# A change to a kernel

A Trainium2 kernel in raw Bass. Each change is traced through the code before it is run; then its result is given, and at the end why.

## The inputs

The reference program's inputs, by name, type and shape:

~~~text
L0_attn_x: float32 [4, 2048, 512]
L0_attn_ln_g: float32 [512]
L0_attn_ln_b: float32 [512]
L0_attn_W_qkv: float32 [512, 1536]
L0_attn_b_qkv: float32 [1536]
L0_attn_W_gate: float32 [512, 512]
L0_attn_b_gate: float32 [512]
L0_attn_W_proj: float32 [512, 512]
L0_attn_b_proj: float32 [512]
L0_ffn_U1: float32 [512, 128]
L0_ffn_V1: float32 [128, 2048]
L0_ffn_b1: float32 [2048]
L0_ffn_U2: float32 [2048, 128]
L0_ffn_V2: float32 [128, 512]
L0_ffn_b2: float32 [512]
~~~

## The kernel

This version passes the check below.

~~~python
import concourse.bass as bass
from concourse import mybir
from contextlib import ExitStack
F32 = mybir.dt.float32
F32R = mybir.dt.float32r
ALU = mybir.AluOpType
ACT = mybir.ActivationFunctionType
AX = mybir.AxisListType
P = 128
BATCHES = 4
SEQ = 2048
DM = 512
HEAD = 32
DFF = 2048
RANK = 128
KT = DM // P
HPG = P // HEAD
FT = DFF // P
PAIRS = FT // 2
CHUNKS = BATCHES * SEQ // P
POSITIONS = SEQ // P
GROUP = 2 * P
GROUPS = CHUNKS // 2
EPS = 1e-5
NH = DM // HEAD
class Chunk:
    def __init__(self, p, off):
        self.p, self.off = p, off
        self.slot = off % 4
        self.half = off % 2
        m = 4 * p + off if isinstance(p, int) else None
        self.exists = m is None or 0 <= m < CHUNKS
        self.first = m is not None and m < BATCHES
        self.row = (p + off // 4) * P
    def done(self, per=1, i=1):
        return self.p * (4 * per) + (per * self.off + i)
    def dmas(self):
        return self.p * 16 + 16 * (self.off // 4 + 1)
class Group:
    def __init__(self, p, off):
        self.p, self.off = p, off
        g = 2 * p + off if isinstance(p, int) else None
        self.exists = g is None or 0 <= g < GROUPS
    def done(self, per=1, i=1):
        return self.p * (2 * per) + (per * self.off + i)
    def chunk(self, a):
        return Chunk(self.p, 2 * self.off + a)
def wait(eng, sem, value):
    if isinstance(value, int) and value <= 0:
        return
    eng.wait_ge(sem, value)
def steps(eng, step):
    for p in (0, 1):
        for b in range(4):
            step(p, b)
    with eng.Fori(2, POSITIONS - 1) as p:
        for b in range(4):
            step(p, b)
    for p in (POSITIONS - 1, POSITIONS):
        for b in range(4):
            step(p, b)
def block_kernel(nc, x, ln_g, ln_b, w_qkv, b_qkv, w_gate, b_gate, w_proj, b_proj,
                 u1, v1, b1, u2, v2, b2, out, carry_dram):
    ctx = ExitStack()
    with ctx:
        def sb(name, shape, dt=F32):
            return ctx.enter_context(nc.sbuf_tensor(name, shape, dt))
        def sb_over(name, over, shape, dt):
            with nc.sbuf_tensor(name, shape, F32) as first:
                pass
            return first, sb(over, shape, dt)
        def sem(name):
            return ctx.enter_context(nc.semaphore(name))
        wx_hi, wx_lo = sb("wx_hi", [P, KT, 4, DM], F32R), sb("wx_lo", [P, KT, 4, DM], F32R)
        wp_hi, wp_lo = sb("wp_hi", [P, KT, DM], F32R), sb("wp_lo", [P, KT, DM], F32R)
        u1_hi, u1_lo = sb("u1_hi", [P, KT, RANK], F32R), sb("u1_lo", [P, KT, RANK], F32R)
        v1_hi, v1_lo = sb("v1_hi", [P, FT, P], F32R), sb("v1_lo", [P, FT, P], F32R)
        u2_hi, u2_lo = sb("u2_hi", [P, FT, RANK], F32R), sb("u2_lo", [P, FT, RANK], F32R)
        v2_hi, v2_lo = sb("v2_hi", [P, DM], F32R), sb("v2_lo", [P, DM], F32R)
        GATE, KEY, QUERY, VALUE = range(4)
        bias = sb("bias", [P, 4, DM])
        bias_proj = sb("bias_proj", [P, DM])
        bias_out = sb("bias_out", [P, DM])
        cols = sb("cols", [P, FT + 2 * KT])
        b1_cols, g_cols, lnb_cols = cols[:, 0:FT], cols[:, FT:FT + KT], cols[:, FT + KT:FT + 2 * KT]
        causal_r = sb("causal", [P, P], F32R)
        causal = causal_r[:, :].bitcast(F32)
        ident = sb("ident", [P, P])
        minus_half, eps_col = sb("minus_half", [P, 1]), sb("eps_col", [P, 1])
        xs = sb("xs", [P, 4, DM])
        x1s = sb("x1s", [P, 4, DM])
        zs = sb("zs", [P, DM])
        gate = sb("gate", [P, DM])
        keys = sb("keys", [P, 2, DM])
        values = sb("values", [P, 2, DM])
        queries = sb("queries", [P, DM])
        query_t, key_hi = sb_over("query_t", "key_hi", [P, DM], F32R)
        query_t = query_t[:, :].rearrange("p (k n) -> p k n", k=KT)
        key_lo = sb("key_lo", [P, DM], F32R)
        key_sums = sb("key_sums", [P, DM])
        vector_rows = gate[0:FT + 2 * KT, 0:P]
        stats, moments = sb("stats", [P, 4, 6]), sb("moments", [P, 4, 2])
        small = sb("small", [P, 4, 6])
        stats1, moments1 = sb("stats1", [P, 6]), sb("moments1", [P, 2])
        small1 = sb("small1", [P, 2])
        gate_sum, gate_scale = sb("gate_sum", [P, 1]), sb("gate_scale", [P, 2])
        den = sb("den", [P, 3, NH])
        zt_hi, zt_lo = sb("zt_hi", [P, KT, P], F32R), sb("zt_lo", [P, KT, P], F32R)
        key_t_hi, key_t_lo = sb("key_t_hi", [P, KT, P], F32R), sb("key_t_lo", [P, KT, P], F32R)
        ot_hi, ot_lo = key_t_hi, key_t_lo
        query_bd_hi = sb("query_bd_hi", [P, KT, HPG, P], F32R)
        query_bd_lo = sb("query_bd_lo", [P, KT, HPG, P], F32R)
        state_bd = sb("state_bd", [P, 4, KT, P])
        probs = sb("probs", [P, 2, HPG * P])
        x1t_hi, x1t_lo = sb("x1t_hi", [P, KT, GROUP], F32R), sb("x1t_lo", [P, KT, GROUP], F32R)
        pt_hi, pt_lo = sb("pt_hi", [P, GROUP], F32R), sb("pt_lo", [P, GROUP], F32R)
        qt_hi, qt_lo = pt_hi, pt_lo
        h_hi = sb("h_hi", [P, 2, 2 * GROUP], F32R)
        h_full, h_lo = sb_over("h_full", "h_lo", [P, 2, 2 * GROUP], F32R)
        lnb_wide = probs[:, 0, :].rearrange("p (k n) -> p k n", k=KT)
        def bank(name):
            return ctx.enter_context(nc.psum_tensor(name, [P, DM], F32))
        ps_a = bank("ps_a")
        ps_b = bank("ps_b")
        ps_t = bank("ps_t")
        ps_c = bank("ps_c")
        ps_d = bank("ps_d")
        ps_h = [bank("ps_h0"), bank("ps_h1")]
        ps_q = bank("ps_q")
        names = """vectors_turned cols_ready stage_hi stage_lo stage_bias bias_done consts_pool state_zero query_zero
            biases vectors wide bias_ready
            x_stats x_small z_ready xb_ready tz_done zt_hi_ready zt_ready
            gate_done gate_evac gate_sig gate_scale_ready
            key_done key_steps key_ready key_hi_ready key_lo_ready
            query_done query_steps query_ready value_done value_ready
            sums_done den_steps tk_done key_t_hi_ready key_t_ready tq_done query_t_ready
            query_bd_hi_ready query_bd_ready
            scores_done probs_ready state_done state_ready ot_done ot_hi_ready ot_ready
            y_done x1_steps x1_small z1_ready x1b_ready tx_done x1t_hi_ready x1t_ready
            p_done pt_hi_ready pt_ready h_done h_full_ready h_hi_ready h_lo_ready
            qacc_done qt_hi_ready qt_ready result_done result_ready carry_in""".split()
        s = {n: sem(n) for n in names}
        x_in = [sem(f"x_in{i}") for i in range(4)]
        stored = [sem(f"stored{i}") for i in range(4)]
        carry_out = [sem(f"carry_out{i}") for i in range(4)]
        stage_in = [sem(f"stage_in{i}") for i in range(4)]
        wq_v = w_qkv.rearrange("(k p) n -> k p n", p=P)
        wg_v = w_gate.rearrange("(k p) n -> k p n", p=P)
        tiles = [(wg_v[k, :, :], wx_hi[:, k, GATE, :], wx_lo[:, k, GATE, :], None, None) for k in range(KT)]
        for group, third in ((KEY, 1), (QUERY, 0), (VALUE, 2)):
            tiles += [(wq_v[k, :, third * DM:(third + 1) * DM], wx_hi[:, k, group, :],
                       wx_lo[:, k, group, :], k, group) for k in range(KT)]
        wp_v = w_proj.rearrange("(k p) n -> k p n", p=P)
        tiles += [(wp_v[k, :, :], wp_hi[:, k, :], wp_lo[:, k, :], None, None) for k in range(KT)]
        flat = "p k n -> p (k n)"
        tiles.append((u1.rearrange("(k p) n -> p k n", p=P), u1_hi[:, :, :].rearrange(flat),
                      u1_lo[:, :, :].rearrange(flat), None, None))
        for i in range(FT // 4):
            four = slice(4 * i, 4 * i + 4)
            tiles.append((v1[:, i * DM:(i + 1) * DM], v1_hi[:, four, :].rearrange(flat),
                          v1_lo[:, four, :].rearrange(flat), None, None))
        for i in range(FT // 4):
            four = slice(4 * i, 4 * i + 4)
            tiles.append((u2[i * DM:(i + 1) * DM, :].rearrange("(k p) n -> p k n", p=P),
                          u2_hi[:, four, :].rearrange(flat), u2_lo[:, four, :].rearrange(flat), None, None))
        tiles.append((v2, v2_hi[:, :], v2_lo[:, :], None, None))
        with_bias = [t for t, tile in enumerate(tiles) if tile[4] is not None]
        bias_order = [KEY, QUERY, VALUE]
        block = ctx.enter_context(nc.Block())
        @block.sync
        def _(sp):
            def load_x(c):
                if not c.exists:
                    return
                wait(sp, s["x1_steps"], Chunk(c.p, c.off - 4).done(3, 1))
                sp.dma_start(xs[:, c.slot, :], x[c.slot, bass.ds(c.row, P), :]).then_inc(x_in[c.slot], 16)
            def store(c):
                sp.wait_ge(s["result_ready"], c.done())
                sp.dma_start(out[c.slot, bass.ds(c.row, P), :], x1s[:, c.slot, :]).then_inc(stored[c.slot], 16)
            at = 0
            for v, k in ((b1, FT), (ln_g, KT), (ln_b, KT)):
                sp.dma_start(vector_rows[at:at + k, :], v.rearrange("(k p) -> k p", p=P))\
                    .then_inc(s["vectors"], 16)
                at += k
            for t, (src, _, _, _, _) in enumerate(tiles):
                slot = x1s[:, t % 4, :]
                if t >= 4:
                    sp.wait_ge(s["stage_lo"], t - 3)
                    used = sum(w <= t - 4 for w in with_bias)
                    if used:
                        sp.wait_ge(s["stage_bias"], used)
                dst = slot if len(src.shape) == 2 else slot.rearrange("p (k n) -> p k n", k=src.shape[1])
                sp.dma_start(dst, src).then_inc(stage_in[t % 4], 16)
                if t < 3:
                    load_x(Chunk(0, t))
            def step(p, b):
                if b % 2:
                    g = Group(p, (b - 5) // 2)
                    for a in range(2):
                        if g.exists:
                            store(g.chunk(a))
                c = Chunk(p, b)
                if c.exists:
                    sp.wait_ge(s["den_steps"], c.done(6, 2))
                    sp.dma_start(carry_dram[c.slot:c.slot + 1, :], key_sums[P - 1:P, :])\
                        .then_inc(carry_out[c.slot], 16)
                after = Chunk(p, b + 1)
                if after.exists and not after.first:
                    sp.wait_ge(carry_out[c.slot], c.dmas())
                    sp.dma_start(key_sums[:, :], carry_dram[after.slot:after.slot + 1, :].broadcast_to([P, DM]))\
                        .then_inc(s["carry_in"], 16)
                load_x(Chunk(p, b + 3))
            steps(sp, step)
            for i in range(4):
                sp.wait_ge(stored[i], 16 * POSITIONS)
                sp.wait_ge(carry_out[i], 16 * POSITIONS)
        @block.gpsimd
        def _(pool):
            E = nc.gpsimd
            E.memset(causal, 1.0).then_inc(s["consts_pool"], 1)
            E.memset(ident[:, :], 0.0).then_inc(s["consts_pool"], 1)
            E.memset(minus_half[:, :], -0.5).then_inc(s["consts_pool"], 1)
            E.memset(eps_col[:, :], EPS).then_inc(s["consts_pool"], 1)
            E.memset(probs[:, 0, :], 1.0).then_inc(s["consts_pool"], 1)
            pool.wait_ge(s["consts_pool"], 5)
            E.affine_select(out=causal_r[:, :], in_=causal, compare_op=ALU.is_ge, fill=0.0, base=0,
                            pattern=[[1, P]], channel_multiplier=-1).then_inc(s["consts_pool"], 1)
            E.affine_select(out=ident[:, :], in_=ident[:, :], compare_op=ALU.not_equal, fill=1.0, base=0,
                            pattern=[[-1, P]], channel_multiplier=1).then_inc(s["consts_pool"], 1)
            pool.wait_ge(s["cols_ready"], 1)
            for k in range(KT):
                E.tensor_scalar(lnb_wide[:, k, :], lnb_wide[:, k, :], lnb_cols[:, k:k + 1], 0.0,
                                ALU.mult, ALU.add).then_inc(s["wide"], 1)
            def tiny(out_, a, b, op, sem_):
                E.tensor_tensor(out_, a, b, op).then_inc(sem_, 1)
            def small_stats(c):
                if not c.exists:
                    return
                var, r, done = moments[:, c.slot, 1:2], small[:, c.slot, :], s["x_small"]
                pool.wait_ge(s["x_stats"], c.done(2, 2))
                wait(pool, s["value_ready"], Chunk(c.p, c.off - 4).done())
                tiny(r[:, 0:1], var, eps_col[:, :], ALU.add, done)
                pool.wait_ge(done, c.done(6, 1))
                tiny(r[:, 1:2], r[:, 0:1], minus_half[:, :], ALU.pow, done)
                pool.wait_ge(done, c.done(6, 2))
                tiny(r[:, 2:3], r[:, 1:2], r[:, 1:2], ALU.mult, done)
                pool.wait_ge(done, c.done(6, 3))
                tiny(r[:, 3:4], r[:, 2:3], var, ALU.mult, done)
                pool.wait_ge(done, c.done(6, 4))
                tiny(r[:, 5:6], r[:, 3:4], eps_col[:, :], ALU.add, done)
                pool.wait_ge(done, c.done(6, 5))
                tiny(r[:, 4:5], r[:, 5:6], minus_half[:, :], ALU.pow, done)
            def add_bias(c):
                if c.exists:
                    pool.wait_ge(s["z_ready"], c.done())
                    E.tensor_tensor(xs[:, c.slot, :], xs[:, c.slot, :], bias_proj[:, :], ALU.add)\
                        .then_inc(s["xb_ready"], 1)
            pool.wait_ge(s["consts_pool"], 7)
            small_stats(Chunk(0, 0))
            pool.wait_ge(s["biases"], 16 * 6)
            small_stats(Chunk(0, 1))
            add_bias(Chunk(0, 0))
            def h_tail(g, i):
                pool.wait_ge(s["h_hi_ready"], g.done(PAIRS, i + 1))
                E.tensor_tensor(h_lo[:, i % 2, :], h_full[:, i % 2, :], h_hi[:, i % 2, :].bitcast(F32),
                                ALU.subtract).then_inc(s["h_lo_ready"], 1)
            def step(p, b):
                n, c, d = Chunk(p, b), Chunk(p, b - 1), Chunk(p, b - 2)
                ffn = Group(p, (b - 3) // 2) if b % 2 else Group(p, (b - 4) // 2)
                pairs = range(4) if b % 2 else range(4, 8)
                if d.exists:
                    pool.wait_ge(s["z1_ready"], d.done())
                    E.tensor_tensor(x1s[:, d.slot, :], x1s[:, d.slot, :], bias_out[:, :], ALU.add)\
                        .then_inc(s["x1b_ready"], 1)
                if n.exists:
                    eps_wide = eps_col[:, :].broadcast_to([P, DM])
                    pool.wait_ge(s["key_steps"], n.done(3, 3))
                    E.tensor_tensor(keys[:, n.half, :], keys[:, n.half, :], eps_wide, ALU.add)\
                        .then_inc(s["key_ready"], 1)
                    pool.wait_ge(s["query_steps"], n.done(3, 3))
                    E.tensor_tensor(queries[:, :], queries[:, :], eps_wide, ALU.add)\
                        .then_inc(s["query_ready"], 1)
                add_bias(Chunk(p, b + 1))
                if ffn.exists:
                    h_tail(ffn, pairs[0])
                    h_tail(ffn, pairs[1])
                if n.exists:
                    pool.wait_ge(s["key_hi_ready"], n.done())
                    E.tensor_tensor(key_lo[:, :], keys[:, n.half, :], key_hi[:, :].bitcast(F32),
                                    ALU.subtract).then_inc(s["key_lo_ready"], 1)
                if ffn.exists:
                    h_tail(ffn, pairs[2])
                    h_tail(ffn, pairs[3])
                if c.exists:
                    pool.wait_ge(s["x1_steps"], c.done(3, 3))
                    wait(pool, s["z1_ready"], d.done())
                    tiny(small1[:, 0:1], moments1[:, 1:2], eps_col[:, :], ALU.add, s["x1_small"])
                    pool.wait_ge(s["x1_small"], c.done(2, 1))
                    tiny(small1[:, 1:2], small1[:, 0:1], minus_half[:, :], ALU.pow, s["x1_small"])
                small_stats(Chunk(p, b + 2))
            steps(pool, step)
        @block.scalar
        def _(act):
            E = nc.scalar
            act.dma_start(bias[:, GATE, :], b_gate.rearrange("(a n) -> a n", a=1).broadcast_to([P, DM]))\
                .then_inc(s["biases"], 16)
            b_row = b_qkv.rearrange("(a n) -> a n", a=1)
            for group, third in ((KEY, 1), (QUERY, 0), (VALUE, 2)):
                act.dma_start(bias[:, group, :], b_row[:, third * DM:(third + 1) * DM].broadcast_to([P, DM]))\
                    .then_inc(s["biases"], 16)
            act.dma_start(bias_proj[:, :], b_proj.rearrange("(a n) -> a n", a=1).broadcast_to([P, DM]))\
                .then_inc(s["biases"], 16)
            act.dma_start(bias_out[:, :], b2.rearrange("(a n) -> a n", a=1).broadcast_to([P, DM]))\
                .then_inc(s["biases"], 16)
            act.wait_ge(s["vectors_turned"], 1)
            E.activation(cols[:, :], ps_q[:, 0:FT + 2 * KT], ACT.Copy).then_inc(s["cols_ready"], 1)
            act.wait_ge(s["cols_ready"], 1)
            for t, (_, hi, _, k, _) in enumerate(tiles):
                act.wait_ge(stage_in[t % 4], 16 * (t // 4 + 1))
                scale = 1.0 if k is None else g_cols[:, k:k + 1]
                E.activation(hi, x1s[:, t % 4, :], ACT.Copy, scale=scale).then_inc(s["stage_hi"], 1)
            def z_head(c):
                if c.exists:
                    act.wait_ge(s["tz_done"], c.done())
                    E.activation(zt_hi[:, :, :].rearrange(flat), ps_t[:, :], ACT.Copy)\
                        .then_inc(s["zt_hi_ready"], 1)
            z_head(Chunk(0, 0))
            def gelu(g, i):
                act.wait_ge(s["h_done"], g.done(PAIRS, i + 1))
                for a in range(2):
                    last = E.activation(h_full[:, i % 2, a * GROUP:(a + 1) * GROUP],
                                        ps_h[i % 2][:, a * GROUP:(a + 1) * GROUP], ACT.Gelu_apprx_tanh,
                                        bias=b1_cols[:, 2 * i + a:2 * i + a + 1])
                last.then_inc(s["h_full_ready"], 1)
            def step(p, b):
                n, c, d = Chunk(p, b), Chunk(p, b - 1), Chunk(p, b - 2)
                ffn = Group(p, (b - 3) // 2) if b % 2 else Group(p, (b - 4) // 2)
                pairs = range(4) if b % 2 else range(4, 8)
                if c.exists:
                    act.wait_ge(s["tq_done"], c.done())
                    E.activation(query_t.rearrange(flat), ps_t[:, :], ACT.Copy)\
                        .then_inc(s["query_t_ready"], 1)
                if n.exists:
                    act.wait_ge(s["gate_evac"], n.done())
                    E.activation(gate[:, :], gate[:, :], ACT.Sigmoid, accum_out=gate_sum[:, :])\
                        .then_inc(s["gate_sig"], 1)
                if c.exists:
                    if c.first:
                        act.wait_ge(s["query_zero"], 2)
                    act.wait_ge(s["query_t_ready"], c.done())
                    for j in range(HPG):
                        rows = slice(HEAD * j, HEAD * (j + 1))
                        last = E.activation(query_bd_hi[rows, :, j, :], query_t[rows, :, :], ACT.Copy)
                    last.then_inc(s["query_bd_hi_ready"], 1)
                if d.exists:
                    act.wait_ge(s["tx_done"], d.done())
                    E.activation(x1t_hi[:, :, d.half * P:(d.half + 1) * P],
                                 ps_t[:, :].rearrange("p (k n) -> p k n", k=KT), ACT.Copy)\
                        .then_inc(s["x1t_hi_ready"], 1)
                if c.exists:
                    act.wait_ge(s["tk_done"], c.done())
                    E.activation(key_t_hi[:, :, :].rearrange(flat), ps_t[:, :], ACT.Copy)\
                        .then_inc(s["key_t_hi_ready"], 1)
                if b % 2 and ffn.exists:
                    act.wait_ge(s["p_done"], ffn.done())
                    E.activation(pt_hi[:, :], ps_c[:, 0:GROUP], ACT.Copy).then_inc(s["pt_hi_ready"], 1)
                if ffn.exists and b % 2 == 0:
                    gelu(ffn, pairs[0])
                if ffn.exists and b % 2:
                    gelu(ffn, pairs[0])
                if ffn.exists:
                    gelu(ffn, pairs[1])
                if n.exists:
                    act.wait_ge(s["key_ready"], n.done())
                    if c.exists:
                        act.wait_ge(s["scores_done"], c.done(KT, 1))
                        act.wait_ge(s["query_bd_ready"], c.done())
                    E.activation(key_hi[:, :], keys[:, n.half, :], ACT.Copy).then_inc(s["key_hi_ready"], 1)
                if ffn.exists:
                    gelu(ffn, pairs[2])
                if c.exists:
                    act.wait_ge(s["ot_done"], c.done())
                    E.activation(ot_hi[:, :, :].rearrange(flat), ps_b[:, :], ACT.Copy)\
                        .then_inc(s["ot_hi_ready"], 1)
                z_head(Chunk(p, b + 1))
                if ffn.exists:
                    gelu(ffn, pairs[3])
                    if b % 2 == 0:
                        act.wait_ge(s["qacc_done"], ffn.done())
                        E.activation(qt_hi[:, :], ps_q[:, 0:GROUP], ACT.Copy).then_inc(s["qt_hi_ready"], 1)
            steps(act, step)
        @block.vector
        def _(dve):
            E = nc.vector
            def x_stats_wait(c):
                if c.exists:
                    dve.wait_ge(x_in[c.slot], c.dmas())
                    wait(dve, s["x_small"], Chunk(c.p, c.off - 4).done(6, 6))
            def x_stats(c):
                if c.exists:
                    E.bn_stats(stats[:, c.slot, :], xs[:, c.slot, :]).then_inc(s["x_stats"], 1)
            def x_moments(c):
                if c.exists:
                    E.bn_aggr(moments[:, c.slot, :], stats[:, c.slot, :]).then_inc(s["x_stats"], 1)
            def x_norm(c):
                if c.exists:
                    dve.wait_ge(s["x_small"], c.done(6, 2))
                    before = Chunk(c.p, c.off - 3)
                    if before.exists:
                        dve.wait_ge(s["tx_done"], before.done())
                    E.tensor_scalar(zs[:, :], xs[:, c.slot, :], moments[:, c.slot, 0:1], small[:, c.slot, 1:2],
                                    ALU.subtract, ALU.mult).then_inc(s["z_ready"], 1)
            for half in (query_bd_hi, query_bd_lo):
                E.memset(half[:, :, :, :].rearrange("p k j n -> p (k j n)").bitcast(F32), 0.0)\
                    .then_inc(s["query_zero"], 1)
            E.memset(state_bd[:, :, :, :].rearrange("p b k n -> p (b k n)"), 0.0).then_inc(s["state_zero"], 1)
            for m in range(2):
                x_stats_wait(Chunk(0, m))
                x_stats(Chunk(0, m))
                dve.wait_ge(s["x_stats"], 2 * m + 1)
                x_moments(Chunk(0, m))
            x_norm(Chunk(0, 0))
            dve.wait_ge(s["cols_ready"], 1)
            for t, (_, hi, lo, k, _) in enumerate(tiles):
                dve.wait_ge(s["stage_hi"], t + 1)
                if k is None:
                    E.tensor_tensor(lo, x1s[:, t % 4, :], hi.bitcast(F32), ALU.subtract)\
                        .then_inc(s["stage_lo"], 1)
                else:
                    E.scalar_tensor_tensor(out=lo, in0=x1s[:, t % 4, :], scalar=g_cols[:, k:k + 1],
                                           in1=hi.bitcast(F32), op0=ALU.mult, op1=ALU.subtract)\
                        .then_inc(s["stage_lo"], 1)
            dve.wait_ge(s["biases"], 16 * 6)
            for i, group in enumerate(bias_order):
                dve.wait_ge(s["bias_done"], i + 1)
                ps = (ps_b, ps_c, ps_d)[i]
                E.tensor_tensor(bias[:, group, :], ps[:, :], bias[:, group, :], ALU.add)\
                    .then_inc(s["bias_ready"], 1)
            dve.wait_ge(s["bias_ready"], 3)
            def z_tail(c):
                if c.exists:
                    dve.wait_ge(s["zt_hi_ready"], c.done())
                    E.tensor_tensor(zt_lo[:, :, :].rearrange(flat), ps_t[:, :],
                                    zt_hi[:, :, :].rearrange(flat).bitcast(F32), ALU.subtract)\
                        .then_inc(s["zt_ready"], 1)
            z_tail(Chunk(0, 0))
            def squared_relu(n, done, chain, ps, group, dst, between=lambda: None):
                dve.wait_ge(done, n.done())
                E.scalar_tensor_tensor(out=dst, in0=ps[:, :], scalar=small[:, n.slot, 4:5],
                                       in1=bias[:, group, :], op0=ALU.mult, op1=ALU.add).then_inc(chain, 1)
                dve.wait_ge(chain, n.done(3, 1))
                E.scalar_tensor_tensor(out=dst, in0=dst, scalar=gate_scale[:, 1:2], in1=gate[:, :],
                                       op0=ALU.mult, op1=ALU.mult).then_inc(chain, 1)
                between()
                dve.wait_ge(chain, n.done(3, 2))
                E.scalar_tensor_tensor(out=dst, in0=dst, scalar=0.0, in1=dst, op0=ALU.max, op1=ALU.mult)\
                    .then_inc(chain, 1)
            def h_head(g, i):
                dve.wait_ge(s["h_full_ready"], g.done(PAIRS, i + 1))
                E.tensor_copy(h_hi[:, i % 2, :], h_full[:, i % 2, :]).then_inc(s["h_hi_ready"], 1)
            def step(p, b):
                n, c, d = Chunk(p, b), Chunk(p, b - 1), Chunk(p, b - 2)
                ffn = Group(p, (b - 3) // 2) if b % 2 else Group(p, (b - 4) // 2)
                pairs = range(4) if b % 2 else range(4, 8)
                def x1t_tail():
                    if d.exists:
                        dve.wait_ge(s["x1t_hi_ready"], d.done())
                        part = slice(d.half * P, (d.half + 1) * P)
                        E.tensor_tensor(x1t_lo[:, :, part], ps_t[:, :].rearrange("p (k n) -> p k n", k=KT),
                                        x1t_hi[:, :, part].bitcast(F32), ALU.subtract).then_inc(s["x1t_ready"], 1)
                if n.exists:
                    dve.wait_ge(s["gate_done"], n.done())
                    E.tensor_tensor(gate[:, :], ps_b[:, :], bias[:, GATE, :], ALU.add)\
                        .then_inc(s["gate_evac"], 1)
                if c.exists:
                    dve.wait_ge(s["query_bd_hi_ready"], c.done())
                    for j in range(HPG):
                        rows = slice(HEAD * j, HEAD * (j + 1))
                        last = E.tensor_tensor(query_bd_lo[rows, :, j, :], query_t[rows, :, :],
                                               query_bd_hi[rows, :, j, :].bitcast(F32), ALU.subtract)
                    last.then_inc(s["query_bd_ready"], 1)
                if n.exists:
                    dve.wait_ge(s["gate_sig"], n.done())
                    E.tensor_scalar(gate_scale[:, 0:1], gate_sum[:, :], 1.0 / DM, EPS, ALU.mult, ALU.add)\
                        .then_inc(s["gate_scale_ready"], 1)
                    dve.wait_ge(s["gate_scale_ready"], n.done(2, 1))
                    E.reciprocal(gate_scale[:, 1:2], gate_scale[:, 0:1]).then_inc(s["gate_scale_ready"], 1)
                    dve.wait_ge(s["gate_scale_ready"], n.done(2, 2))
                    dve.wait_ge(s["x_small"], n.done(6, 6))
                    squared_relu(n, s["key_done"], s["key_steps"], ps_a, KEY, keys[:, n.half, :],
                                 x1t_tail)
                else:
                    x1t_tail()
                if b % 2:
                    g = Group(p, (b - 5) // 2)
                    for a in range(2):
                        if g.exists:
                            r = g.chunk(a)
                            ps = (ps_d, ps_c)[a]
                            dve.wait_ge(s["result_done"], g.done(2, a + 1))
                            dve.wait_ge(s["x1b_ready"], r.done())
                            E.tensor_tensor(x1s[:, r.slot, :], ps[:, :], x1s[:, r.slot, :], ALU.add)\
                                .then_inc(s["result_ready"], 1)
                if n.exists:
                    if c.exists:
                        dve.wait_ge(s["tq_done"], c.done())
                    squared_relu(n, s["query_done"], s["query_steps"], ps_b, QUERY, queries[:, :])
                x_norm(Chunk(p, b + 1))
                if c.exists:
                    dve.wait_ge(s["key_t_hi_ready"], c.done())
                    E.tensor_tensor(key_t_lo[:, :, :].rearrange(flat), ps_t[:, :],
                                    key_t_hi[:, :, :].rearrange(flat).bitcast(F32), ALU.subtract)\
                        .then_inc(s["key_t_ready"], 1)
                if b % 2 and ffn.exists:
                    dve.wait_ge(s["pt_hi_ready"], ffn.done())
                    E.tensor_tensor(pt_lo[:, :], ps_c[:, 0:GROUP], pt_hi[:, :].bitcast(F32), ALU.subtract)\
                        .then_inc(s["pt_ready"], 1)
                if ffn.exists and b % 2 == 0:
                    h_head(ffn, pairs[0])
                if n.exists:
                    dve.wait_ge(s["value_done"], n.done())
                    E.scalar_tensor_tensor(out=values[:, n.half, :], in0=ps_a[:, :],
                                           scalar=small[:, n.slot, 4:5], in1=bias[:, VALUE, :],
                                           op0=ALU.mult, op1=ALU.add).then_inc(s["value_ready"], 1)
                if ffn.exists and b % 2:
                    h_head(ffn, pairs[0])
                if ffn.exists:
                    h_head(ffn, pairs[1])
                if c.exists:
                    for ft in range(KT):
                        ps = (ps_c, ps_d)[ft % 2]
                        dve.wait_ge(s["scores_done"], c.done(KT, ft + 1))
                        E.tensor_tensor(probs[:, ft % 2, :].rearrange("p (j t) -> p j t", j=HPG),
                                        ps[:, :].rearrange("p (j t) -> p j t", j=HPG),
                                        causal.unsqueeze(1).broadcast_to([P, HPG, P]), ALU.mult)\
                            .then_inc(s["probs_ready"], 1)
                        if ft == 1 and ffn.exists:
                            h_head(ffn, pairs[2])
                    dve.wait_ge(s["state_done"], c.done())
                    for j in range(HPG):
                        q = slice(HEAD * j, HEAD * (j + 1))
                        mine = state_bd[q, c.slot, :, q]
                        new = ps_c[:, :].rearrange("p (k n) -> p k n", k=KT)[q, :, q]
                        last = E.tensor_tensor(mine, new, mine, ALU.add)
                    last.then_inc(s["state_ready"], 1)
                    dve.wait_ge(s["ot_hi_ready"], c.done())
                    E.tensor_tensor(ot_lo[:, :, :].rearrange(flat), ps_b[:, :],
                                    ot_hi[:, :, :].rearrange(flat).bitcast(F32), ALU.subtract)\
                        .then_inc(s["ot_ready"], 1)
                elif ffn.exists:
                    h_head(ffn, pairs[2])
                z_tail(Chunk(p, b + 1))
                if ffn.exists:
                    h_head(ffn, pairs[3])
                if n.exists:
                    den_steps = s["den_steps"]
                    dve.wait_ge(s["sums_done"], n.done())
                    if c.exists:
                        dve.wait_ge(carry_out[c.slot], c.dmas())
                    if n.first:
                        E.tensor_copy(key_sums[:, :], ps_b[:, :]).then_inc(den_steps, 1)
                    else:
                        dve.wait_ge(s["carry_in"], Chunk(n.p, n.off - 4).done(16, 16))
                        E.tensor_tensor(key_sums[:, :], ps_b[:, :], key_sums[:, :], ALU.add).then_inc(den_steps, 1)
                    dve.wait_ge(den_steps, n.done(6, 1))
                    dve.wait_ge(s["query_ready"], n.done())
                    E.tensor_tensor(gate[:, :], key_sums[:, :], queries[:, :], ALU.mult).then_inc(den_steps, 1)
                    dve.wait_ge(den_steps, n.done(6, 2))
                    E.tensor_reduce(den[:, 0, :], gate[:, :].rearrange("p (h d) -> p h d", d=HEAD), AX.X,
                                    ALU.add).then_inc(den_steps, 1)
                    dve.wait_ge(den_steps, n.done(6, 3))
                    E.tensor_scalar(den[:, 1, :], den[:, 0, :], EPS, None, ALU.add).then_inc(den_steps, 1)
                    dve.wait_ge(den_steps, n.done(6, 4))
                    E.reciprocal(den[:, 2, :], den[:, 1, :]).then_inc(den_steps, 1)
                    dve.wait_ge(den_steps, n.done(6, 5))
                    by_head = queries[:, :].rearrange("p (h d) -> p h d", d=HEAD)
                    E.tensor_tensor(by_head, by_head, den[:, 2, :].unsqueeze(2).broadcast_to([P, NH, HEAD]),
                                    ALU.mult).then_inc(den_steps, 1)
                if c.exists:
                    dve.wait_ge(s["y_done"], c.done())
                    dve.wait_ge(s["xb_ready"], c.done())
                    before = Chunk(c.p, c.off - 4)
                    if before.exists:
                        dve.wait_ge(stored[c.slot], before.dmas())
                    E.tensor_tensor(x1s[:, c.slot, :], ps_a[:, :], xs[:, c.slot, :], ALU.add)\
                        .then_inc(s["x1_steps"], 1)
                    dve.wait_ge(s["x1_steps"], c.done(3, 1))
                    E.bn_stats(stats1[:, :], x1s[:, c.slot, :]).then_inc(s["x1_steps"], 1)
                    dve.wait_ge(s["x1_steps"], c.done(3, 2))
                    wait(dve, s["x1_small"], d.done(2, 2))
                ahead = Chunk(p, b + 2)
                x_stats_wait(ahead)
                x_stats(ahead)
                if c.exists:
                    E.bn_aggr(moments1[:, :], stats1[:, :]).then_inc(s["x1_steps"], 1)
                if ahead.exists:
                    dve.wait_ge(s["x_stats"], ahead.done(2, 1))
                if c.exists:
                    dve.wait_ge(s["x1_small"], c.done(2, 2))
                    after = Chunk(p, b + 1)
                    if after.exists:
                        dve.wait_ge(s["tz_done"], after.done())
                    elif d.exists:
                        dve.wait_ge(s["tx_done"], d.done())
                    E.tensor_scalar(zs[:, :], x1s[:, c.slot, :], moments1[:, 0:1], small1[:, 1:2],
                                    ALU.subtract, ALU.mult).then_inc(s["z1_ready"], 1)
                x_moments(ahead)
                if ffn.exists and b % 2 == 0:
                    dve.wait_ge(s["qt_hi_ready"], ffn.done())
                    E.tensor_tensor(qt_lo[:, :], ps_q[:, 0:GROUP], qt_hi[:, :].bitcast(F32), ALU.subtract)\
                        .then_inc(s["qt_ready"], 1)
            steps(dve, step)
        @block.tensor
        def _(pe):
            E = nc.tensor
            def product(ps, weights, moving, start=True, stop=True):
                last = len(weights) - 1
                for i, ((wh, wl), (mh, ml)) in enumerate(zip(weights, moving)):
                    E.matmul(ps, wh, mh, start=start and i == 0, stop=False)
                    E.matmul(ps, wh, ml, start=False, stop=False)
                    mm = E.matmul(ps, wl, mh, start=False, stop=stop and i == last)
                return mm
            def transpose4(src, done):
                for k in range(KT):
                    mm = E.transpose(ps_t[:, k * P:(k + 1) * P], src[:, k * P:(k + 1) * P], ident[:, :])
                mm.then_inc(done, 1)
            def project(group, ps, done):
                product(ps[:, :], [(zt_hi[:, k, :], zt_lo[:, k, :]) for k in range(KT)],
                        [(wx_hi[:, k, group, :], wx_lo[:, k, group, :]) for k in range(KT)]).then_inc(done, 1)
            pe.wait_ge(s["vectors"], 48)
            pe.wait_ge(s["consts_pool"], 7)
            rows = FT + 2 * KT
            E.transpose(ps_q[:, 0:rows], vector_rows, ident[0:rows, 0:rows]).then_inc(s["vectors_turned"], 1)
            pe.wait_ge(s["wide"], KT)
            for i, t in enumerate(with_bias):
                k, group = tiles[t][3], tiles[t][4]
                pe.wait_ge(stage_in[t % 4], 16 * (t // 4 + 1))
                ps = (ps_b, ps_c, ps_d)[bias_order.index(group)]
                mm = E.matmul(ps[:, :], lnb_wide[:, k, :], x1s[:, t % 4, :], start=k == 0, stop=k == KT - 1)
                mm.then_inc(s["stage_bias"], 1)
                if k == KT - 1:
                    pe.wait_ge(s["stage_bias"], i + 1)
                    E.transpose(ps_q[:, 0:P], ident[:, :], ident[:, :]).then_inc(s["bias_done"], 1)
            def tz(c):
                if not c.exists:
                    return
                pe.wait_ge(s["z_ready"], c.done())
                before = Chunk(c.p, c.off - 2)
                if before.exists:
                    pe.wait_ge(s["key_t_ready"], before.done())
                transpose4(zs, s["tz_done"])
            tz(Chunk(0, 0))
            def h_pair(g, i):
                if i == 0:
                    pe.wait_ge(s["pt_ready"], g.done())
                if i >= 2:
                    pe.wait_ge(s["h_full_ready"], g.done(PAIRS, i - 1))
                else:
                    wait(pe, s["h_full_ready"], Group(g.p, g.off - 1).done(PAIRS, PAIRS - 1 + i))
                for a in range(2):
                    j = 2 * i + a
                    mm = product(ps_h[i % 2][:, a * GROUP:(a + 1) * GROUP], [(v1_hi[:, j, :], v1_lo[:, j, :])],
                                 [(pt_hi[:, :], pt_lo[:, :])])
                mm.then_inc(s["h_done"], 1)
            def q_pair(g, i):
                pe.wait_ge(s["h_lo_ready"], g.done(PAIRS, i + 1))
                if i == 0:
                    wait(pe, s["qt_ready"], Group(g.p, g.off - 1).done())
                cols = [slice(a * GROUP, (a + 1) * GROUP) for a in range(2)]
                mm = product(ps_q[:, 0:GROUP], [(u2_hi[:, 2 * i + a, :], u2_lo[:, 2 * i + a, :]) for a in range(2)],
                             [(h_hi[:, i % 2, q], h_lo[:, i % 2, q]) for q in cols],
                             start=i == 0, stop=i == PAIRS - 1)
                if i == PAIRS - 1:
                    mm.then_inc(s["qacc_done"], 1)
            def step(p, b):
                n, c, d = Chunk(p, b), Chunk(p, b - 1), Chunk(p, b - 2)
                ffn = Group(p, (b - 3) // 2) if b % 2 else Group(p, (b - 4) // 2)
                result = Group(p, (b - 5) // 2) if b % 2 else None
                pairs = range(4) if b % 2 else range(4, 8)
                if n.exists:
                    pe.wait_ge(s["zt_ready"], n.done())
                    if c.exists:
                        pe.wait_ge(s["den_steps"], c.done(6, 1))
                    else:
                        pe.wait_ge(s["stage_lo"], len(tiles))
                        pe.wait_ge(s["bias_ready"], 3)
                    project(GATE, ps_b, s["gate_done"])
                if c.exists:
                    pe.wait_ge(s["den_steps"], c.done(6, 6))
                    if n.exists:
                        pe.wait_ge(s["zt_ready"], n.done())
                    else:
                        pe.wait_ge(s["key_t_ready"], d.done())
                    transpose4(queries, s["tq_done"])
                if n.exists:
                    if d.exists:
                        pe.wait_ge(s["x1_steps"], d.done(3, 1))
                    project(KEY, ps_a, s["key_done"])
                if d.exists:
                    pe.wait_ge(s["z1_ready"], d.done())
                    if c.exists:
                        pe.wait_ge(s["query_t_ready"], c.done())
                    else:
                        pe.wait_ge(s["key_t_ready"], d.done())
                    transpose4(zs, s["tx_done"])
                if result is not None and result.exists:
                    pe.wait_ge(s["qt_ready"], result.done())
                    for a in range(2):
                        cols = slice(a * P, (a + 1) * P)
                        ps = (ps_d, ps_c)[a]
                        before = d if d.exists else Chunk(0, CHUNKS - 1)
                        if a == 0:
                            pe.wait_ge(s["probs_ready"], before.done(KT, KT))
                        else:
                            pe.wait_ge(s["state_ready"], before.done())
                        product(ps[:, :], [(qt_hi[:, cols], qt_lo[:, cols])], [(v2_hi[:, :], v2_lo[:, :])])\
                            .then_inc(s["result_done"], 1)
                if n.exists:
                    pe.wait_ge(s["gate_evac"], n.done())
                    project(QUERY, ps_b, s["query_done"])
                if c.exists:
                    if d.exists:
                        pe.wait_ge(s["x1t_ready"], d.done())
                    else:
                        pe.wait_ge(s["query_t_ready"], c.done())
                    pe.wait_ge(s["key_ready"], c.done())
                    transpose4(keys[:, c.half, :], s["tk_done"])
                if b % 2 and ffn.exists:
                    pe.wait_ge(s["x1t_ready"], d.done())
                    pe.wait_ge(s["state_ready"], d.done())
                    if result.exists:
                        pe.wait_ge(s["result_ready"], result.chunk(1).done())
                    product(ps_c[:, 0:GROUP], [(u1_hi[:, k, :], u1_lo[:, k, :]) for k in range(KT)],
                            [(x1t_hi[:, k, :], x1t_lo[:, k, :]) for k in range(KT)]).then_inc(s["p_done"], 1)
                if ffn.exists and b % 2 == 0:
                    h_pair(ffn, pairs[0])
                if n.exists:
                    pe.wait_ge(s["key_steps"], n.done(3, 1))
                    project(VALUE, ps_a, s["value_done"])
                if ffn.exists and b % 2:
                    h_pair(ffn, pairs[0])
                if ffn.exists:
                    h_pair(ffn, pairs[1])
                if c.exists:
                    pe.wait_ge(s["query_bd_ready"], c.done())
                    pe.wait_ge(s["key_t_ready"], c.done())
                    if n.exists:
                        pe.wait_ge(s["query_steps"], n.done(3, 1))
                    else:
                        pe.wait_ge(s["den_steps"], c.done(6, 1))
                    if not c.first:
                        pe.wait_ge(s["state_ready"], Chunk(c.p, c.off - 4).done())
                        for ft in range(KT):
                            E.matmul(ps_b[:, ft * P:(ft + 1) * P], state_bd[:, c.slot, ft, :],
                                     query_t[:, ft, :], start=ft == 0, stop=False, skip_group_check=True)
                    def scores(ft):
                        ps = (ps_c, ps_d)[ft % 2]
                        if ft >= 2:
                            pe.wait_ge(s["probs_ready"], c.done(KT, ft - 1))
                        else:
                            if result is not None and result.exists:
                                pe.wait_ge(s["result_ready"], result.chunk(1 - ft).done())
                            if b % 2 and ffn.exists and ft == 0:
                                pe.wait_ge(s["pt_ready"], ffn.done())
                            if d.exists:
                                if ft == 0:
                                    pe.wait_ge(s["state_ready"], d.done())
                                else:
                                    pe.wait_ge(s["probs_ready"], d.done(KT, KT))
                        product(ps[:, :], [(key_t_hi[:, ft, :], key_t_lo[:, ft, :])],
                                [(query_bd_hi[:, ft, :, :].rearrange("p j t -> p (j t)"),
                                  query_bd_lo[:, ft, :, :].rearrange("p j t -> p (j t)"))])\
                            .then_inc(s["scores_done"], 1)
                    def mix(ft):
                        pe.wait_ge(s["probs_ready"], c.done(KT, ft + 1))
                        for j in range(HPG):
                            h = ft * HPG + j
                            mm = E.matmul(ps_b[HEAD * j:HEAD * (j + 1), ft * P:(ft + 1) * P],
                                          values[:, c.half, h * HEAD:(h + 1) * HEAD],
                                          probs[:, ft % 2, j * P:(j + 1) * P],
                                          start=c.first and ft == 0, stop=True,
                                          tile_position=(0, HEAD * j), skip_group_check=True)
                        return mm
                    scores(0)
                    scores(1)
                    pe.wait_ge(s["value_ready"], c.done())
                    mix(0)
                if ffn.exists:
                    q_pair(ffn, pairs[0])
                    h_pair(ffn, pairs[2])
                if c.exists:
                    scores(2)
                    mix(1)
                if ffn.exists:
                    q_pair(ffn, pairs[1])
                if c.exists:
                    scores(3)
                    mix(2)
                    pe.wait_ge(s["probs_ready"], c.done(KT, 3))
                    for ft in range(KT):
                        cols = slice(ft * P, (ft + 1) * P)
                        mm = E.matmul(ps_c[:, cols], keys[:, c.half, cols], values[:, c.half, cols],
                                      start=True, stop=True)
                    mm.then_inc(s["state_done"], 1)
                    mix(3).then_inc(s["ot_done"], 1)
                tz(Chunk(p, b + 1))
                if ffn.exists:
                    h_pair(ffn, pairs[3])
                    q_pair(ffn, pairs[2])
                if n.exists:
                    if c.exists:
                        pe.wait_ge(s["ot_ready"], c.done())
                    pe.wait_ge(s["key_lo_ready"], n.done())
                    E.matmul(ps_b[:, :], causal_r[:, :], key_hi[:, :], start=True, stop=False)
                    E.matmul(ps_b[:, :], causal_r[:, :], key_lo[:, :], start=False, stop=True)\
                        .then_inc(s["sums_done"], 1)
                if c.exists:
                    pe.wait_ge(s["ot_ready"], c.done())
                    if n.exists:
                        pe.wait_ge(s["value_ready"], n.done())
                    elif d.exists:
                        pe.wait_ge(s["x1_steps"], d.done(3, 1))
                    product(ps_a[:, :], [(ot_hi[:, k, :], ot_lo[:, k, :]) for k in range(KT)],
                            [(wp_hi[:, k, :], wp_lo[:, k, :]) for k in range(KT)]).then_inc(s["y_done"], 1)
                if ffn.exists:
                    q_pair(ffn, pairs[3])
            steps(pe, step)
_INS = ['L0_attn_x', 'L0_attn_ln_g', 'L0_attn_ln_b', 'L0_attn_W_qkv', 'L0_attn_b_qkv', 'L0_attn_W_gate',
        'L0_attn_b_gate', 'L0_attn_W_proj', 'L0_attn_b_proj', 'L0_ffn_U1', 'L0_ffn_V1', 'L0_ffn_b1',
        'L0_ffn_U2', 'L0_ffn_V2', 'L0_ffn_b2']
def kernel(**inputs):
    import numpy as _np
    import concourse.bacc as _bacc
    from concourse import mybir as _mybir
    from concourse.bass_utils import run_bass_kernel_spmd as _run
    nc = _bacc.Bacc("TRN2", target_bir_lowering=False, num_devices=1, dynamic_dma_scratch_size=64)
    arrays, args = {}, []
    for name in _INS:
        a = _np.ascontiguousarray(inputs[name])
        arrays[name] = a
        args.append(nc.dram_tensor(name, a.shape, _mybir.dt.from_np(a.dtype), kind="ExternalInput").ap())
    out = nc.dram_tensor("out", (BATCHES, SEQ, DM), _mybir.dt.float32, kind="ExternalOutput").ap()
    carry_dram = nc.dram_tensor("carry_rows", (BATCHES, DM), _mybir.dt.float32, kind="Internal").ap()
    block_kernel(nc, *args, out, carry_dram)
    r = _run(nc, [arrays], core_ids=[0])
    return r.results[0]["out"]
~~~

## The check

Each version is built for the chip and then run in the instruction-level simulator with its race detector on. The run must end, and the outputs must be finite and agree with the reference within bounds. A version can fail by a data race, a semaphore race, a deadlock, NaN or inf, wrong values, a read of memory that it has not written, or a refusal by the build. The simulator fills memory that was never written with NaN and refuses most reads of bytes that still belong to an earlier tile.

## Change 1, to the kernel above

~~~diff
--- before.py
+++ after.py
@@ -272,6 +272,24 @@
                     pool.wait_ge(s["z1_ready"], d.done())
                     E.tensor_tensor(x1s[:, d.slot, :], x1s[:, d.slot, :], bias_out[:, :], ALU.add)\
                         .then_inc(s["x1b_ready"], 1)
+                if c.exists:
+                    if c.first:
+                        pool.wait_ge(s["query_zero"], 2)
+                    if d.exists:
+                        pool.wait_ge(s["x1b_ready"], d.done())
+                    if Chunk(p, b + 1).exists:
+                        pool.wait_ge(s["x_small"], Chunk(p, b + 1).done(6, 6))
+                    elif n.exists:
+                        pool.wait_ge(s["x1_small"], d.done(2, 2))
+                    for j in range(HPG):
+                        rows = slice(HEAD * j, HEAD * (j + 1))
+                        pool.wait_ge(s["query_bd_hi_ready"], c.done(HPG, j + 1))
+                        if j:
+                            pool.wait_ge(s["query_bd_ready"], c.done(HPG, j))
+                        E.tensor_tensor(query_bd_lo[rows, :, j, :], query_t[rows, :, :],
+                                        query_bd_hi[rows, :, j, :].bitcast(F32), ALU.subtract)\
+                            .then_inc(s["query_bd_ready"], 1)
+                    pool.wait_ge(s["query_bd_ready"], c.done(HPG, HPG))
                 if n.exists:
                     eps_wide = eps_col[:, :].broadcast_to([P, DM])
                     pool.wait_ge(s["key_steps"], n.done(3, 3))
@@ -344,19 +362,19 @@
                     act.wait_ge(s["gate_evac"], n.done())
                     E.activation(gate[:, :], gate[:, :], ACT.Sigmoid, accum_out=gate_sum[:, :])\
                         .then_inc(s["gate_sig"], 1)
+                if d.exists:
+                    act.wait_ge(s["tx_done"], d.done())
+                    E.activation(x1t_hi[:, :, d.half * P:(d.half + 1) * P],
+                                 ps_t[:, :].rearrange("p (k n) -> p k n", k=KT), ACT.Copy)\
+                        .then_inc(s["x1t_hi_ready"], 1)
                 if c.exists:
                     if c.first:
                         act.wait_ge(s["query_zero"], 2)
                     act.wait_ge(s["query_t_ready"], c.done())
                     for j in range(HPG):
                         rows = slice(HEAD * j, HEAD * (j + 1))
-                        last = E.activation(query_bd_hi[rows, :, j, :], query_t[rows, :, :], ACT.Copy)
-                    last.then_inc(s["query_bd_hi_ready"], 1)
-                if d.exists:
-                    act.wait_ge(s["tx_done"], d.done())
-                    E.activation(x1t_hi[:, :, d.half * P:(d.half + 1) * P],
-                                 ps_t[:, :].rearrange("p (k n) -> p k n", k=KT), ACT.Copy)\
-                        .then_inc(s["x1t_hi_ready"], 1)
+                        E.activation(query_bd_hi[rows, :, j, :], query_t[rows, :, :], ACT.Copy)\
+                            .then_inc(s["query_bd_hi_ready"], 1)
                 if c.exists:
                     act.wait_ge(s["tk_done"], c.done())
                     E.activation(key_t_hi[:, :, :].rearrange(flat), ps_t[:, :], ACT.Copy)\
@@ -374,7 +392,7 @@
                     act.wait_ge(s["key_ready"], n.done())
                     if c.exists:
                         act.wait_ge(s["scores_done"], c.done(KT, 1))
-                        act.wait_ge(s["query_bd_ready"], c.done())
+                        act.wait_ge(s["query_bd_ready"], c.done(HPG, HPG))
                     E.activation(key_hi[:, :], keys[:, n.half, :], ACT.Copy).then_inc(s["key_hi_ready"], 1)
                 if ffn.exists:
                     gelu(ffn, pairs[2])
@@ -472,14 +490,6 @@
                     dve.wait_ge(s["gate_done"], n.done())
                     E.tensor_tensor(gate[:, :], ps_b[:, :], bias[:, GATE, :], ALU.add)\
                         .then_inc(s["gate_evac"], 1)
-                if c.exists:
-                    dve.wait_ge(s["query_bd_hi_ready"], c.done())
-                    for j in range(HPG):
-                        rows = slice(HEAD * j, HEAD * (j + 1))
-                        last = E.tensor_tensor(query_bd_lo[rows, :, j, :], query_t[rows, :, :],
-                                               query_bd_hi[rows, :, j, :].bitcast(F32), ALU.subtract)
-                    last.then_inc(s["query_bd_ready"], 1)
-                if n.exists:
                     dve.wait_ge(s["gate_sig"], n.done())
                     E.tensor_scalar(gate_scale[:, 0:1], gate_sum[:, :], 1.0 / DM, EPS, ALU.mult, ALU.add)\
                         .then_inc(s["gate_scale_ready"], 1)
@@ -742,7 +752,7 @@
                 if ffn.exists:
                     h_pair(ffn, pairs[1])
                 if c.exists:
-                    pe.wait_ge(s["query_bd_ready"], c.done())
+                    pe.wait_ge(s["query_bd_ready"], c.done(HPG, HPG))
                     pe.wait_ge(s["key_t_ready"], c.done())
                     if n.exists:
                         pe.wait_ge(s["query_steps"], n.done(3, 1))
~~~

### Trace

1. The diff in order.
   - Pool `step`: new block that computes `query_bd_lo` from `query_t` and `query_bd_hi`, in four parts. It waits on `query_zero`, `x1b_ready`, `x_small` or `x1_small`, and `query_bd_hi_ready`, and increments `query_bd_ready` four times per chunk.
   - Scalar `step`: the `x1t_hi` copy moves before the `query_bd_hi` copies, and each copy increments `query_bd_hi_ready`.
   - Scalar, before `key_hi`: the `query_bd_ready` target becomes `c.done(HPG, HPG)`.
   - Vector `step`: the `query_bd_lo` block goes, and two `if n.exists` bodies merge.
   - PE, before scores: target becomes `c.done(HPG, HPG)`.

2. Counts. `done(4, i)` gives `16*p + 4*off + i`. At p=0, b=1, c is chunk 0 with off 0, so the Scalar increments reach 1, 2, 3, 4 and Pool waits for 1, 2, 3, 4. At p=1, b=0, off=-1 gives 16-4+i = 13..16, chunk 3 after 12. At p=7, b=2, off=1 gives 112+4+i = 117..120, chunk 29. At p=16, b=0 the values are 253..256, chunk 63. Every wait on either semaphore now uses the factor 4: Pool, Scalar before `key_hi`, PE before scores. The old vector wait is gone. No stale per-1 target is left.

3. Can the new self-waits on Pool never be met? `x_small` for `Chunk(p, b + 1)` is incremented by `small_stats(Chunk(p, b + 2))` at the end of the previous step; at b=1 of p=0 chunk 2 was handled in step 0. At p=15, b=3, chunk 64 does not exist and n=63 does, so `x1_small` for d=61 is awaited; it was raised in step b=2, where 61 was c. At p=16, b=0 neither branch applies. `x1b_ready` for d is raised just above. All are increments of earlier Pool instructions.

4. Is there a cycle through the reordered Scalar queue? Scalar now waits `tx_done` for d before `query_bd_hi`. PE reaches that transpose after GATE n, the transpose of `queries`, KEY n (needing `x1_steps` d), then `z1_ready` d and `query_t_ready` c. The first Scalar instruction of the step gives `query_t_ready`; vector gave `z1_ready` in the previous step. None needs `query_bd_ready`. Pool waits on Scalar's four copies, then on `key_steps`; vector gets there through `gate_sig` and needs `x1t_hi_ready` in `between()`, which Scalar issues before the copies. Scalar's later wait on `key_ready` n depends on Pool, whose block depends only on copies already issued. No circle forms. In the tail, p=16, b=0, vector takes `else: x1t_tail()`, PE issues tx for 62 after `query_t_ready` 63, and the same order holds.

5. `query_t` shares bytes with `key_hi` through `sb_over`. Could Scalar overwrite them while Pool still reads? `key_hi` for n is written after `scores_done` for c and `act.wait_ge(s["query_bd_ready"], c.done(HPG, HPG))`. Value 4 for chunk 0 comes only from the j=3 part, and Pool waits for each earlier part before issuing the next, so all four reads are complete. The next `query_t` write comes after that again. When n does not exist, no later `key_hi` or `query_t` write exists. Closed.

6. Read after write for Pool: `query_t` is written by Scalar, which waits on its own `query_t_ready` before the copies; each copy's increment then covers both `query_t` and the 32 rows of `query_bd_hi` that part j reads. The increment sits on the engine instruction itself, and the Trainium skill's PSUM page says such updates fire on completion.

7. Write after read on `query_bd_lo`: PE reads it in scores of d. Does Pool order behind those without a direct wait? Pool's `query_bd_hi_ready` wait follows Scalar's wait on `tq_done` for c. PE issues that transpose after `scores(3)` of d, and the Trainium skill's TensorE page has matmuls complete in program order. The Scalar copies into `query_bd_hi` rest on the same chain. For c.first, `query_zero` at 2 also covers the vector memset of `query_bd_lo`, needed because Pool now writes over it. Pool's own rewrite in the next step follows the closing wait on `(HPG, HPG)`.

8. The GPSIMD page warns that consecutive Pool instructions do not hold the cores together. Part j touches partitions 32j..32j+31 in inputs and output alike, and every part is awaited. Nothing preceding on Pool writes these tensors. Its following neighbour adds to `keys`, separate bytes.

9. Semaphore order: four Scalar increments without waits between them, Pool waiting for intermediate values. One engine with a strict FIFO makes them, so each value names one increment. `pool.wait_ge(s["query_bd_ready"], c.done(HPG, j))` plus the final wait serialise the Pool increments of `query_bd_ready`.

10. Operand legality on Pool: `query_t` is the F32 tensor that `sb_over` returns first, `query_bd_hi` is bitcast to F32, output is F32R; `key_lo` on Pool uses the same types. All are SBUF, starting at partition 0, 32, 64 or 96, innermost runs 128. No PSUM operand.

11. What left with the vector block? Its wait implied Scalar past the `query_t` read of `ps_t`. PE's tx waits `query_t_ready` itself, and tk waits `x1t_ready` or `query_t_ready`. Vector's read of `ps_t` follows `x1t_hi_ready`, so the two readers of that bank stay apart, and PE writes it again only after `x1t_ready`. Vector's `queries` write has its own `tq_done`; `gate_scale` has `gate_sig`.

12. What left with the vector's increment? PE's state and score writes have their own waits: `query_steps` or `den_steps` for `ps_b`, `state_ready`, `probs_ready`, `result_ready` and `pt_ready` for `ps_c`/`ps_d`. `x1t_hi`, now written earlier, still follows `tx_done`, behind the previous group's `p_done` product on PE. Nothing leaned on the removed increment.

13. Weighing: no fault appeared in counts, cycles, bytes or operand rules, and the arithmetic is the same subtraction. The riskiest new access is Pool's read of `query_t` against the `key_hi` write over the same bytes; the `query_bd_ready` wait at `c.done(HPG, HPG)` in the Scalar queue closes it. The forecast is a pass.

Verdict before the run: it passes the check (chance of passing: 90 in 100).

### Result

The version passed the check.

## Why change 1 passed

A near version failed with a data race:

~~~text
RaceCondition: Serialization hazard (Pool instruction with Q7 core 2 reading SBUF partitions 32-47 then Pool instruction with Q7 core 0 reading SBUF partitions 32-47): the earlier instruction is Pool instruction #39 and engine Pool is only synchronized with Pool instructions through #38 when the current instruction issues; two Q7 cores both reading, or both writing, the same 16 SBUF partitions at the same time can corrupt data and hang the Pool engine (seen on trn2 hardware). Make the Pool engine wait for the earlier instruction's completion before it issues the current one.
Earlier instruction:
[cut]
~~~

From that version to this one:

~~~diff
--- before.py
+++ after.py
@@ -276,10 +276,19 @@
                     if c.first:
                         pool.wait_ge(s["query_zero"], 2)
+                    if d.exists:
+                        pool.wait_ge(s["x1b_ready"], d.done())
+                    if Chunk(p, b + 1).exists:
+                        pool.wait_ge(s["x_small"], Chunk(p, b + 1).done(6, 6))
+                    elif n.exists:
+                        pool.wait_ge(s["x1_small"], d.done(2, 2))
                     for j in range(HPG):
                         rows = slice(HEAD * j, HEAD * (j + 1))
                         pool.wait_ge(s["query_bd_hi_ready"], c.done(HPG, j + 1))
-                        last = E.tensor_tensor(query_bd_lo[rows, :, j, :], query_t[rows, :, :],
-                                               query_bd_hi[rows, :, j, :].bitcast(F32), ALU.subtract)
-                    last.then_inc(s["query_bd_ready"], 1)
+                        if j:
+                            pool.wait_ge(s["query_bd_ready"], c.done(HPG, j))
+                        E.tensor_tensor(query_bd_lo[rows, :, j, :], query_t[rows, :, :],
+                                        query_bd_hi[rows, :, j, :].bitcast(F32), ALU.subtract)\
+                            .then_inc(s["query_bd_ready"], 1)
+                    pool.wait_ge(s["query_bd_ready"], c.done(HPG, HPG))
                 if n.exists:
                     eps_wide = eps_col[:, :].broadcast_to([P, DM])
@@ -384,5 +393,5 @@
                     if c.exists:
                         act.wait_ge(s["scores_done"], c.done(KT, 1))
-                        act.wait_ge(s["query_bd_ready"], c.done())
+                        act.wait_ge(s["query_bd_ready"], c.done(HPG, HPG))
                     E.activation(key_hi[:, :], keys[:, n.half, :], ACT.Copy).then_inc(s["key_hi_ready"], 1)
                 if ffn.exists:
@@ -744,5 +753,5 @@
                     h_pair(ffn, pairs[1])
                 if c.exists:
-                    pe.wait_ge(s["query_bd_ready"], c.done())
+                    pe.wait_ge(s["query_bd_ready"], c.done(HPG, HPG))
                     pe.wait_ge(s["key_t_ready"], c.done())
                     if n.exists:
~~~

The delicate place is the start partition of the new Pool subtractions. The deciding rule comes from the message: two Q7 cores must not read, or both write, the same 16 partitions at once. Cores are counted from the operand's start. A `tensor_tensor` on all 128 partitions has core 2 on partitions 32-47, while part j=1, starting at 32, has core 0 there. The Trainium skill's GPSIMD page adds that consecutive Pool instructions are no barrier between cores.

The near version issued the four parts with no wait for the preceding Pool work. Its message names core 2, then core 0, reading 32-47. Part j=0 uses only cores 0 and 1, so #39 is a wider instruction, likely the last `tiny` of `small_stats`, whose completion nothing awaited there; the pair is cut. The passing version puts `pool.wait_ge(s["x_small"], Chunk(p, b + 1).done(6, 6))` before the parts. The `x1b_ready` wait does the same for the `bias_out` add.

Parts j and j+1 have disjoint partitions, and `c.done(HPG, j)` orders them. The closing `c.done(HPG, HPG)` wait holds back the full-width `keys` add after part j=3. At p=16, b=0 neither branch applies; `z1_ready` for d already implies its `x1_small` is complete.

On a chip. No chip run of this version is shown, and a pass in the simulator leaves that open.

The trace in hindsight. The forecast was right, but the trace closed the real risk only in part. Step 8 raised the core overlap and credited the waits on each part. It then judged neighbours by tensor, while the message's rule counts partitions whatever bytes are touched. Step 3 tested `x_small` and `x1_small` only for a circle, never as the fence against full-width Pool work.

Step 8 is also false in "Nothing preceding on Pool writes these tensors": the block of the step before writes `query_bd_lo`, as step 7 says. Step 13 ranks `query_t` against `key_hi` as the riskiest access; the near version failed elsewhere. The counts 1 to 4, 13 to 16, 117 to 120 and 253 to 256 hold. The pass shows no cycle in the simulator.

To carry over. When work moved to Pool starts at partition 32, 64 or 96, check that the Pool instructions just before and after it with another start partition are awaited, even if they touch other tensors, because the core map follows the operand's start.
